# Gate and up weight quantisation moved from the vector engine to PE accumulation, with the start-up order of the scalar, tensor and vector engines rearranged around it

A Trainium2 kernel in raw Bass, reviewed for correctness before it was run.

## The reference

~~~python
import numpy as np
import jax
import jax.numpy as jnp
def _softmax(x, axis=-1):
    return jax.nn.softmax(x, axis=axis)
def _gelu(x):
    return jax.nn.gelu(x, approximate=True)
def _silu(x):
    return jax.nn.silu(x)
def _sigmoid(x):
    return jax.nn.sigmoid(x)
def _layernorm(x, axis=-1, eps=1e-05):
    m = jnp.mean(x, axis=axis, keepdims=True)
    v = jnp.var(x, axis=axis, keepdims=True)
    return (x - m) / jnp.sqrt(v + eps)
def _scatter_add(tgt, idx, src, axis=0):
    return tgt.at[idx].add(src)
def _segment_sum(src, seg, n):
    return jax.ops.segment_sum(src, seg, n)
kernel_name = 'mk_prb_d1_jaxref_r8_e799ad'
def setup_inputs(seed: int=0):
    np.random.seed(seed)
    _w = jnp.asarray
    def _L0_attn_setup():
        import jax, jax.numpy as jnp
        import numpy as np
        B, L, D = (4, 512, 128)
        PHAZOR_SCALE_START = 32.0
        PHAZOR_SCALE_END = 2048.0
        key = jax.random.key(seed)
        ks = jax.random.split(key, 7)
        x = jax.random.normal(ks[0], (B, L, D), dtype=jnp.float32)
        phazor_init_re = jax.random.normal(ks[1], (D,), dtype=jnp.float32)
        phazor_init_im = jax.random.normal(ks[2], (D,), dtype=jnp.float32)
        phazor_angle = jax.random.normal(ks[3], (D,), dtype=jnp.float32)
        ln_minus_ln_phazor_abs = jax.random.normal(ks[4], (D,), dtype=jnp.float32)
        last_conv_re = jax.random.normal(ks[5], (D,), dtype=jnp.float32)
        last_conv_im = jax.random.normal(ks[6], (D,), dtype=jnp.float32)
        ln_phazor_scale = jnp.exp(jnp.linspace(np.log(1.0 / PHAZOR_SCALE_START), np.log(1.0 / PHAZOR_SCALE_END), D)).astype(jnp.float32)
        return {'x': x, 'phazor_init_re': phazor_init_re, 'phazor_init_im': phazor_init_im, 'phazor_angle': phazor_angle, 'ln_minus_ln_phazor_abs': ln_minus_ln_phazor_abs, 'last_conv_re': last_conv_re, 'last_conv_im': last_conv_im, 'ln_phazor_scale': ln_phazor_scale}
    _L0_attn_in = _L0_attn_setup()
    def _L0_ffn_setup():
        import jax, jax.numpy as jnp
        import numpy as np
        BLOCK = 16
        _GRID = jnp.array([0.0, 0.5, 1.0, 1.5, 2.0, 3.0, 4.0, 6.0], dtype=jnp.float32)
        _MID = jnp.array([0.25, 0.75, 1.25, 1.75, 2.5, 3.5, 5.0], dtype=jnp.float32)
        def fp4_quant_dequant(x):
            shape = x.shape
            xb = x.reshape(shape[:-1] + (shape[-1] // BLOCK, BLOCK))
            scale = jnp.max(jnp.abs(xb), axis=-1, keepdims=True) / 6.0
            scale = jnp.maximum(scale, jnp.float32(1e-12))
            xn = xb / scale
            idx = jnp.searchsorted(_MID, jnp.abs(xn))
            q = _GRID[idx] * jnp.sign(xn) * scale
            return q.reshape(shape)
        def fp4_linear(x, w):
            xq = fp4_quant_dequant(x)
            wq = fp4_quant_dequant(w)
            return jnp.einsum('bsk,nk->bsn', xq, wq)
        key = jax.random.key(seed)
        k1, k2, k3, k4 = jax.random.split(key, 4)
        H, I = (128, 352)
        x = jax.random.normal(k1, (4, 512, H), dtype=jnp.float32)
        w_gate = jax.random.normal(k2, (I, H), dtype=jnp.float32) * 0.02
        w_up = jax.random.normal(k3, (I, H), dtype=jnp.float32) * 0.02
        w_down = jax.random.normal(k4, (H, I), dtype=jnp.float32) * 0.02
        return {'x': x, 'w_gate': w_gate, 'w_up': w_up, 'w_down': w_down}
    _L0_ffn_in = _L0_ffn_setup()
    _d = {'L0_attn_x': _L0_attn_in['x'], 'L0_attn_phazor_init_re': _L0_attn_in['phazor_init_re'], 'L0_attn_phazor_init_im': _L0_attn_in['phazor_init_im'], 'L0_attn_phazor_angle': _L0_attn_in['phazor_angle'], 'L0_attn_ln_minus_ln_phazor_abs': _L0_attn_in['ln_minus_ln_phazor_abs'], 'L0_attn_last_conv_re': _L0_attn_in['last_conv_re'], 'L0_attn_last_conv_im': _L0_attn_in['last_conv_im'], 'L0_attn_ln_phazor_scale': _L0_attn_in['ln_phazor_scale'], 'L0_ffn_w_gate': _L0_ffn_in['w_gate'], 'L0_ffn_w_up': _L0_ffn_in['w_up'], 'L0_ffn_w_down': _L0_ffn_in['w_down']}
    _x0 = _d['L0_attn_x']
    _d['L0_attn_x'] = jax.random.normal(jax.random.fold_in(jax.random.key(seed), 1), (4, 1024, 128), dtype=_x0.dtype)
    del _x0
    return _d
def reference(L0_attn_x, L0_attn_phazor_init_re, L0_attn_phazor_init_im, L0_attn_phazor_angle, L0_attn_ln_minus_ln_phazor_abs, L0_attn_last_conv_re, L0_attn_last_conv_im, L0_attn_ln_phazor_scale, L0_ffn_w_gate, L0_ffn_w_up, L0_ffn_w_down):
    def _L0_attn_ref(x, phazor_init_re, phazor_init_im, phazor_angle, ln_minus_ln_phazor_abs, last_conv_re, last_conv_im, ln_phazor_scale):
        import jax, jax.numpy as jnp
        import numpy as np
        B, L, D = (4, 512, 128)
        PHAZOR_SCALE_START = 32.0
        PHAZOR_SCALE_END = 2048.0
        b, length, d = x.shape
        dtype = x.dtype
        xc = x.astype(jnp.complex64)
        decay = jnp.exp(ln_minus_ln_phazor_abs)
        phazor = jnp.exp((phazor_angle * 1j - decay) * ln_phazor_scale)
        t = jnp.arange(length, dtype=jnp.float32)[:, None]
        phazor_progression = phazor[None, :] ** t
        phazor_init = phazor_init_re + 1j * phazor_init_im
        filt = phazor_progression * phazor_init[None, :]
        filter_fft = jnp.fft.fft(filt, n=2 * length, axis=0)
        x_fft = jnp.fft.fft(xc, n=2 * length, axis=1)
        conv_filter_x = jnp.fft.ifft(filter_fft[None] * x_fft, axis=1)[:, :length]
        last_conv = (last_conv_re + 1j * last_conv_im)[None, None, :]
        conv_with_past = conv_filter_x + last_conv * phazor_progression[None] * phazor[None, None, :]
        gate = 1.0 - jnp.exp(-decay * ln_phazor_scale)
        y = conv_with_past * gate
        return y.real.astype(dtype)
    def _L0_ffn_ref(x, w_gate, w_up, w_down):
        import jax, jax.numpy as jnp
        import numpy as np
        BLOCK = 16
        _GRID = jnp.array([0.0, 0.5, 1.0, 1.5, 2.0, 3.0, 4.0, 6.0], dtype=jnp.float32)
        _MID = jnp.array([0.25, 0.75, 1.25, 1.75, 2.5, 3.5, 5.0], dtype=jnp.float32)
        def fp4_quant_dequant(x):
            shape = x.shape
            xb = x.reshape(shape[:-1] + (shape[-1] // BLOCK, BLOCK))
            scale = jnp.max(jnp.abs(xb), axis=-1, keepdims=True) / 6.0
            scale = jnp.maximum(scale, jnp.float32(1e-12))
            xn = xb / scale
            idx = jnp.searchsorted(_MID, jnp.abs(xn))
            q = _GRID[idx] * jnp.sign(xn) * scale
            return q.reshape(shape)
        def fp4_linear(x, w):
            xq = fp4_quant_dequant(x)
            wq = fp4_quant_dequant(w)
            return jnp.einsum('bsk,nk->bsn', xq, wq)
        gate = fp4_linear(x, w_gate)
        y = fp4_linear(x, w_up)
        h = jax.nn.silu(gate) * y
        return fp4_linear(h, w_down)
    x = L0_attn_x
    xn = _layernorm(x, axis=-1)
    x = x + _L0_attn_ref(xn, L0_attn_phazor_init_re, L0_attn_phazor_init_im, L0_attn_phazor_angle, L0_attn_ln_minus_ln_phazor_abs, L0_attn_last_conv_re, L0_attn_last_conv_im, L0_attn_ln_phazor_scale) + _L0_ffn_ref(xn, L0_ffn_w_gate, L0_ffn_w_up, L0_ffn_w_down)
    return x
_drawn_inputs = setup_inputs
def setup_inputs(seed=0):
    import zlib
    import numpy as np
    out = dict(_drawn_inputs(seed))
    spreads = {}
    factors = {'L0_attn_last_conv_re': 53.045,
     'L0_attn_last_conv_im': 64.0,
     'L0_ffn_w_gate': 5.634,
     'L0_ffn_w_up': 5.477,
     'L0_ffn_w_down': 5.499,
     'L0_attn_phazor_init_im': 6.199,
     'L0_attn_phazor_angle': 5.148}
    for name, (base, spread) in spreads.items():
        noise = np.random.default_rng([zlib.crc32(name.encode()), seed]).standard_normal(out[name].shape)
        drawn = base * np.exp(spread * noise) if base else spread * noise
        out[name] = jnp.asarray(drawn.astype(out[name].dtype))
    for name, factor in factors.items():
        out[name] = (out[name] * factor).astype(out[name].dtype)
    return out
~~~

## The kernel before

This version passed the check below.

Parts that the change does not touch are left out, as marked.

~~~python
import math
import concourse.bass as bass
from concourse import mybir
from contextlib import ExitStack
def build(nc, x_in, params_in, w_in, out):
    F32, BF16, I32 = mybir.dt.float32, mybir.dt.bfloat16, mybir.dt.int32
    ALU = mybir.AluOpType
    ACT = mybir.ActivationFunctionType
    X_AXIS = mybir.AxisListType.X
    B, L, D = x_in.shape
    P = 128
    I = w_in.shape[1] - 6 * P
    NCH = 3
    ROWS = [min(P, I - P * c) for c in range(NCH)]
    CUT = [min(P * c, I - P) for c in range(NCH)]
    TWICE = P * (NCH - 1) - CUT[-1]
    BLK = 16
    TG = 4
    PAIR = 2
    GT = TG * P
    HALVES = L // GT
    NG = B * HALVES
    NT = B * L // P
    NP = NT // PAIR
    XB = D // BLK
    HB = I // BLK
    WB = w_in.shape[1] // BLK
    HBP = PAIR * HB
    XBG = TG * XB
    GU = 2 * NCH * P
    FIRST = 3
    TINY = 1e-12
    NUDGE = 1.0 + 2.0 ** -22
    K = 2.0 ** 22
    FLOOR = 1.5 * K
    BEND = 2.0 ** 23 / 12
    BASE = 2.0 ** 24 / 3
    ROUND = 1.5 * 2.0 ** 23
# ... lines 39 to 41 left out
    with ctx:
        def sb(name, shape, dt=F32):
            return ctx.enter_context(nc.sbuf_tensor(name, shape, dt))
        def ps(name, shape):
            return ctx.enter_context(nc.psum_tensor(name, shape, F32))
        def sem(name):
            return ctx.enter_context(nc.semaphore(name))
        x_all = sb("x_all", [P, NT, D])
        par = sb("par", [P, 7])
        w_raw = sb("w_raw", [P, WB * BLK])
        w_q = sb("w_q", [P, WB * BLK])
        w_big = sb("w_big", [P, GU], BF16)
        w_amax = sb("w_amax", [P, WB])
        w_scale = sb("w_scale", [P, WB])
        w_inv = sb("w_inv", [P, WB])
        wg_T = sb("wg_T", [P, I])
        wu_T = sb("wu_T", [P, I])
        wd_T = sb("wd_T", [P, NCH, D])
        ident = sb("ident", [P, P])
        consts = sb("consts", [P, 4])
        steps = sb("steps", [P, GT + 1], I32)
        turns = sb("turns", [P, GT + 1])
        whole = sb("whole", [P, GT + 1])
        fold = sb("fold", [P, GT + 1])
        diag = [sb(f"diag{k}", [P, P]) for k in range(3)]
        cos_t = sb("cos_t", [P, GT + 1])
        sin_t = sb("sin_t", [P, GT + 1])
        in_re = sb("in_re", [P, GT])
        in_im = sb("in_im", [P, GT])
# ... lines 71 to 104 left out
        hq_T = [sb(f"hq_T{k}", [P, NCH * P]) for k in range(3)]
        ps_u = ps("ps_u", [P, 2 * PAIR, 512])
        ps_g = ps("ps_g", [P, 512])
        ps_x = ps("ps_x", [P, 512])
        ps_h = ps("ps_h", [P, 512])
        ps_o = ps("ps_o", [P, 512])
        s_par = sem("par_loaded")
        s_w = sem("w_loaded")
        s_x = [sem(f"x_loaded{g}") for g in range(NG)]
        s_const = sem("const_columns")
        s_idz = sem("ident_zeroed")
        s_ident = sem("ident_ready")
        s_iota = sem("steps_ready")
        s_theta = sem("theta_step")
        s_dexp = sem("decay_rate_ready")
        s_vec = sem("vec_step")
        s_decay = sem("decay_and_gate_ready")
        s_dcol = sem("decay_columns_in_psum")
        s_turns = sem("turns_ready")
        s_whole = sem("whole_turns_step")
        s_frac = sem("part_turns_ready")
        s_fold = sem("folded_turns_ready")
        s_sin = sem("sine_ready")
        s_cos = sem("cosine_ready")
        s_diag = sem("diagonals_ready")
        s_tab = sem("in_table_in_psum")
        s_intab = sem("in_tables_ready")
        s_outtab = sem("out_tables_ready")
        s_init = sem("first_state_step")
        s_part = sem("turn_products")
        s_turned = sem("state_turned")
        s_wstep = sem("w_quant_step")
        s_wv = sem("w_over_scale")
        s_wabs = sem("w_abs_ready")
        s_winv = sem("w_inverses_ready")
        s_wq = sem("gate_up_quantised")
        s_dv = sem("w_down_over_scale")
        s_dsq = sem("w_down_squared")
        s_dbig = sem("w_down_big_ready")
        s_dt = sem("w_down_shifted")
        s_dr = sem("w_down_rounded")
        s_dq = sem("w_down_quantised")
        s_wT = sem("w_transposed")
        s_wTc = sem("w_T_copied")
        s_wcut = sem("w_overlap_cleared")
        s_bn = sem("moments_ready")
# ... lines 151 to 189 left out
        (V_CR, V_CI, V_ANG, V_LND, V_LASTR, V_LASTI, V_SC) = range(7)
        def blocks(ap):
            return ap.rearrange("p (b e) -> p b e", e=BLK)
        def spread(ap):
            return ap.unsqueeze(2).to_broadcast([ap.shape[0], ap.shape[1], BLK])
        def flat(t):
            return t.rearrange("p j n -> p (j n)")
        def col(n):
# ... lines 198 to 203 left out
        X_COLS = slice(HBP, HBP + XBG)
        def in_tiles(t):
            return t[:, :].rearrange("d (p j) -> d j p", j=TG)
        def slot(q):
            return ps_u[:, q % 2 * PAIR:(q % 2 + 1) * PAIR, :]
        def in_slot(q, j0=0, j1=PAIR):
            return slot(q)[:, j0:j1, 0:I]
        def slot_blocks(q, j0=0, j1=PAIR):
            return in_slot(q, j0, j1).rearrange("p j (b e) -> p j b e", e=BLK)
        def maxima(q):
            return slot(q)[:, 0, I:I + HBP + XBG]
        def sums(n, count):
            bank = (ps_h, ps_o)[n]
            return [bank[:, k * count:(k + 1) * count] for k in range(5)]
        def decay_row(q):
            return slot(q)[:, 0, 511:512].to_broadcast([P, GT])
        def pair_scales(t, j0=0, j1=PAIR):
            a = t[:, j0 * HB:j1 * HB].rearrange("p (j b) -> p j b", b=HB).unsqueeze(3)
            return a.to_broadcast([P, j1 - j0, HB, BLK])
        def x_scale(g):
            return den_x[g][:, :] if g < FIRST else den[2 * (g - 2) % 4][:, X_COLS]
        def x_inverse(g):
            return inv_x[g][:, :] if g < FIRST else inv[0][:, X_COLS]
        def with_x(q):
            return q % 2 == 0 and FIRST <= q // 2 + 2 < NG
        def hq_blocks(q, j0=0, j1=PAIR):
            return hq[q % 3][:, j0:j1, :].rearrange("p j (b e) -> p j b e", e=BLK)
        def hn_blocks(q, j0=0, j1=PAIR):
            return hn[q % 3][:, j0:j1, :].rearrange("p j (b e) -> p j b e", e=BLK)
        w_v = flat(ps_u[:, :, :])[:, 0:GU]
        LAST = NP - 1
        def parts(q):
            return ((0, PAIR),) if q < LAST else tuple((j, j + 1) for j in range(PAIR))
        def done(q, n=None):
            return q + 1 if q < LAST else LAST + 1 + (PAIR - 1 if n is None else n)
        def x_parts(g):
            return ((0, GT // 2), (GT // 2, GT)) if g == 0 else ((0, GT),)
        def x_done(g, n=1):
            return g + 1 + n
        @block.sync
        def _(sp):
            for g in range(NG):
                if g == HALVES:
                    sp.dma_start(w_raw[:, :], w_in[:, :]).then_inc(s_w, 16)
                sp.dma_start(x_all[:, g * TG:(g + 1) * TG, :], x_tiles[g]).then_inc(s_x[g], 16)
            for g in range(NG - 1):
                sp.wait_ge(s_oc, g + 1)
                sp.dma_start(out_tiles[g], x_all[:, g * TG:(g + 1) * TG, :]).then_inc(s_store, 16)
            for n, (j0, j1) in enumerate(((0, 2), (2, 3), (3, 4))):
                sp.wait_ge(s_oc, NG + n + 1)
                sp.dma_start(out_tiles[NG - 1][:, j0:j1, :],
                             x_all[:, (NG - 1) * TG + j0:(NG - 1) * TG + j1, :]).then_inc(s_store, 16)
            sp.wait_ge(s_store, 16 * (NG + 2))
        @block.gpsimd
        def _(pool):
            pool.iota(steps[:, :], pattern=[[1, GT + 1]], base=0, channel_multiplier=0).then_inc(s_iota, 1)
            pool.memset(ident[:, :], 0.0).then_inc(s_idz, 1)
            for c, value in ((base_c, BASE), (quarter_c, math.pi / 2), (round_c, ROUND), (unround_c, -ROUND)):
                pool.memset(c, value).then_inc(s_const, 1)
            pool.wait_ge(s_idz, 1)
            pool.affine_select(out=ident[:, :], in_=ident[:, :], compare_op=ALU.not_equal, fill=1.0,
                               base=0, pattern=[[-1, P]], channel_multiplier=1).then_inc(s_ident, 1)
            pool.wait_ge(s_theta, 2)
            pool.wait_ge(s_iota, 1)
# ... lines 268 to 294 left out
            def part_turns():
                pool.wait_ge(s_whole, 2)
                pool.wait_ge(s_stats, 1)
                pool.tensor_tensor(turns[:, :], turns[:, :], whole[:, :], ALU.subtract).then_inc(s_frac, 1)
            def first_state():
                pool.wait_ge(s_sin, 1)
# ... lines 301 to 305 left out
                pool.wait_ge(s_init, 4)
                pool.tensor_tensor(first_re, col(16), col(14), ALU.subtract).then_inc(s_init, 1)
                pool.tensor_tensor(first_im, col(17), col(15), ALU.add).then_inc(s_init, 1)
                pool.tensor_scalar(neg_turn, sin_t[:, GT:GT + 1], -1.0, None, ALU.mult).then_inc(s_init, 1)
            def divide_x(g, n, c0, c1):
                if g < FIRST:
                    pool.wait_ge(s_xrc, 2 * g + 2)
# ... lines 313 to 316 left out
                pool.tensor_tensor(blocks(xv[g % 3][:, c0:c1]), blocks(xn[g % 3][:, c0:c1]),
                                   spread(x_inverse(g)[:, c0 // BLK:c1 // BLK]), ALU.mult).then_inc(s_xv, 1)
            def shift_x(g, n, c0, c1):
                pool.wait_ge(s_xbig, x_done(g, n))
                pool.tensor_tensor(xt[g % 2][:, c0:c1], xbig[g % 2][:, c0:c1], xv[g % 3][:, c0:c1],
                                   ALU.subtract).then_inc(s_xt, 1)
            def shift_back_x(g, n, c0, c1):
                pool.wait_ge(s_xt, x_done(g, n))
                pool.tensor_tensor(xt[g % 2][:, c0:c1], xbig[g % 2][:, c0:c1], xt[g % 2][:, c0:c1],
                                   ALU.subtract).then_inc(s_xr, 1)
            def scale_x(g, n, c0, c1):
                pool.wait_ge(s_xr, x_done(g, n))
                pool.tensor_tensor(blocks(xv[g % 3][:, c0:c1]), blocks(xt[g % 2][:, c0:c1]),
                                   spread(x_scale(g)[:, c0 // BLK:c1 // BLK]), ALU.mult).then_inc(s_xq, 1)
            def divide_down():
                pool.wait_ge(s_winv, 1)
                pool.tensor_tensor(blocks(wd_v[:, :]), blocks(w_raw[:, GU:]), spread(w_inv[:, GU // BLK:]),
                                   ALU.mult).then_inc(s_dv, 1)
            def round_down():
                pool.wait_ge(s_dbig, 1)
                pool.tensor_tensor(wd_v[:, :], wd_big[:, :], wd_v[:, :], ALU.subtract).then_inc(s_dt, 1)
                pool.wait_ge(s_dt, 1)
                pool.tensor_tensor(wd_v[:, :], wd_big[:, :], wd_v[:, :], ALU.subtract).then_inc(s_dr, 1)
                pool.wait_ge(s_dr, 1)
                pool.tensor_tensor(blocks(w_q[:, GU:]), blocks(wd_v[:, :]), spread(w_scale[:, GU // BLK:]),
                                   ALU.mult).then_inc(s_dq, 1)
            def demodulate(g, table, u, ready, scanned, n_table):
                pool.wait_ge(s_xnTc, g + 1)
                if g == 0:
                    pool.wait_ge(s_intab, n_table)
                if g >= 2:
                    pool.wait_ge(scanned, g - 1)
# ... lines 349 to 354 left out
            def modulate(g, table, state, scanned, y, ready, n_table):
# ... lines 356 to 358 left out
                if g >= 3:
                    pool.wait_ge(s_down, TG * (g - 2))
                pool.tensor_tensor(y[g % 3][:, :], state[g % 2][:, :], table[:, :],
                                   ALU.mult).then_inc(ready, 1)
# ... lines 363 to 388 left out
            for q in range(NP):
                g = q // 2
                if q % 2 == 0:
                    if q == 2:
                        modulate_re(0)
                        modulate_im(0)
                        pool.wait_ge(s_wTc, 3)
                        pool.memset(wd_T[0:TWICE, NCH - 1, :], 0.0).then_inc(s_wcut, 1)
                    elif g > 0:
                        modulate_im(g - 1)
# ... lines 399 to 404 left out
                else:
# ... lines 406 to 416 left out
                    if g + 2 < NG:
                        shift_back_x(g + 2, 1, 0, GT)
                        scale_x(g + 2, 1, 0, GT)
                    if 0 < g < NG - 1:
                        demodulate_re(g + 1)
            pool.wait_ge(s_hn, done(LAST, 0))
            pool.wait_ge(s_hT, PAIR * (LAST - 2))
            pool.tensor_tensor(hq_blocks(LAST, 0, 1), hn_blocks(LAST, 0, 1), pair_scales(den[LAST % 4], 0, 1),
                               ALU.mult).then_inc(s_hq, 1)
        @block.scalar
        def _(act):
            act.dma_start(par[:, :], params_in[:, :]).then_inc(s_par, 16)
            act.wait_ge(s_par, 16)
            act.activation(col(0), p(V_LND), ACT.Exp).then_inc(s_dexp, 1)
            act.activation(silu[0][:, 0, 0:1], p(V_LND), ACT.Silu)
            TURN = 2 * math.pi * (1 - 2.0 ** -22)
            def whole_turns():
                act.wait_ge(s_const, 4)
                act.wait_ge(s_turns, 1)
                act.activation(whole[:, :], turns[:, :], ACT.Identity, bias=round_c).then_inc(s_whole, 1)
                act.wait_ge(s_whole, 1)
                act.activation(whole[:, :], whole[:, :], ACT.Identity, bias=unround_c).then_inc(s_whole, 1)
            def sine_and_cosine():
                act.wait_ge(s_frac, 1)
                act.activation(sin_t[:, :], turns[:, :], ACT.Sin, scale=TURN).then_inc(s_sin, 1)
                act.activation(fold[:, :], turns[:, :], ACT.Abs).then_inc(s_fold, 1)
                act.wait_ge(s_fold, 1)
                act.activation(cos_t[:, :], fold[:, :], ACT.Sin, bias=quarter_c, scale=-TURN).then_inc(s_cos, 1)
            def diagonals():
                act.wait_ge(s_ident, 1)
                act.mul(diag[0][:, :], ident[:, :], p(V_CR)).then_inc(s_diag, 1)
                act.mul(diag[1][:, :], ident[:, :], p(V_CI)).then_inc(s_diag, 1)
                act.wait_ge(s_diag, 1)
                act.mul(diag[2][:, :], diag[0][:, :], -1.0).then_inc(s_diag, 1)
            def copy_in_table(n):
                act.wait_ge(s_tab, n + 1)
                act.copy((in_re, in_im)[n][:, :], ps_o[:, :]).then_inc(s_intab, 1)
            def out_tables():
                act.wait_ge(s_decay, 1)
                act.wait_ge(s_sin, 1)
                act.wait_ge(s_cos, 1)
                act.mul(out_re[:, :], cos_t[:, 0:GT], gate).then_inc(s_outtab, 1)
                act.mul(out_im[:, :], sin_t[:, 0:GT], neg_gate).then_inc(s_outtab, 1)
            def turn_state(g):
                b = g // HALVES
# ... lines 462 to 465 left out
                if b == 0:
                    act.wait_ge(s_init, 7)
                act.mul(turned[:, b, 2:3], im, neg_turn).then_inc(s_part, 1)
                act.mul(turned[:, b, 3:4], im, cos_c).then_inc(s_part, 1)
                act.wait_ge(s_part, 2 * b + 1)
                act.activation(turned[:, b, 0:1], re, ACT.Identity, scale=cos_c,
                               bias=turned[:, b, 2:3]).then_inc(s_turned, 1)
                act.wait_ge(s_part, 2 * b + 2)
                act.activation(turned[:, b, 1:2], re, ACT.Identity, scale=sin_c,
                               bias=turned[:, b, 3:4]).then_inc(s_turned, 1)
            def decay_columns():
                act.wait_ge(s_decay, 1)
                act.wait_ge(s_wq, 1)
                act.wait_ge(s_xrc, 4)
                for q in range(2):
                    act.copy(slot(q)[:, 0, 511:512], decay).then_inc(s_dcol, 1)
            def abs_w():
                act.wait_ge(s_wv, 1)
                act.activation(w_big[:, :], w_v, ACT.Abs, scale=K).then_inc(s_wabs, 1)
            def copy_weight(n):
                src, dst = ((ps_u[:, 3, :], wg_T[:, :]), (ps_h, wu_T[:, :]), (ps_o, flat(wd_T[:, :, :])))[n]
                act.wait_ge(s_wT, n + 1)
                act.copy(dst, src[:, 0:dst.shape[1]]).then_inc(s_wTc, 1)
            def big_down():
                act.wait_ge(s_dv, 1)
                act.activation(wd_sq[:, :], wd_v[:, :], ACT.Square, scale=math.sqrt(BEND)).then_inc(s_dsq, 1)
                act.wait_ge(s_dsq, 1)
                act.activation(wd_big[:, :], wd_sq[:, :], ACT.Identity, bias=base_c).then_inc(s_dbig, 1)
            def normalise(g, j0, j1):
                if g >= 3 and j0 == 0:
                    act.wait_ge(s_xv, x_done(g - 3))
                    act.wait_ge(s_xnT, g - 2)
                    act.wait_ge(s_xam, g - 2)
                for j in range(j0, j1):
                    t = g * TG + j
                    act.activation(xn[g % 3][:, j * D:(j + 1) * D], x_all[:, t, :], ACT.Identity,
                                   scale=rstd[:, t:t + 1], bias=shift[:, t:t + 1]).then_inc(s_xn, 1)
            def big_x(g, n, c0, c1):
                act.wait_ge(s_xv, x_done(g, n))
                if g >= 1:
                    act.wait_ge(s_xbig, x_done(g - 1))
                act.activation(xsq[:, c0:c1], xv[g % 3][:, c0:c1], ACT.Square,
                               scale=math.sqrt(BEND)).then_inc(s_xsq, 1)
                act.wait_ge(s_xsq, x_done(g, n))
                if g >= 2:
                    act.wait_ge(s_xr, x_done(g - 2))
                act.activation(xbig[g % 2][:, c0:c1], xsq[:, c0:c1], ACT.Identity, bias=base_c).then_inc(s_xbig, 1)
            def copy_xnT(g):
                act.wait_ge(s_xnT, g + 1)
                if g >= 2:
                    act.wait_ge(s_ure, g - 1)
                    act.wait_ge(s_uim, g - 1)
                act.copy(in_tiles(xn_T[g % 2]), ps_x[:, :].rearrange("d (j p) -> d j p", j=TG)).then_inc(s_xnTc, 1)
            def copy_xqT(g, n, c0, c1):
                act.wait_ge(s_xqT, x_done(g, n))
                if g >= 2:
                    act.wait_ge(s_up, TG * (g - 1))
                act.copy(xq_T[g % 2][:, c0:c1], ps_x[:, c0:c1]).then_inc(s_xqTc, 1)
            def silu_tile(t):
                q, j = t // PAIR, t % PAIR
# ... lines 526 to 529 left out
            def copy_hT(t):
                act.wait_ge(s_hT, t + 1)
                if t >= 3:
                    act.wait_ge(s_down, t - 2)
                act.copy(hq_T[t % 3][:, :], ps_h[:, 0:NCH * P]).then_inc(s_hTc, 1)
            def big_h(q, n, j0, j1):
                act.wait_ge(s_hv, done(q, n))
                act.activation(big[q % 2][:, j0:j1, :], in_slot(q, j0, j1), ACT.Abs, scale=K).then_inc(s_big, 1)
            def copy_out(g):
                act.wait_ge(s_down, TG * (g + 1))
                act.copy(flat(x_all[:, g * TG:(g + 1) * TG, :]), ps_o[:, :]).then_inc(s_oc, 1)
            whole_turns()
            diagonals()
            act.wait_ge(s_stats, 1)
            normalise(0, 0, TG)
            sine_and_cosine()
            normalise(1, 0, PAIR)
            abs_w()
            for n, (c0, c1) in enumerate(x_parts(0)):
                big_x(0, n, c0, c1)
            normalise(1, PAIR, TG)
            copy_in_table(0)
            copy_weight(0)
            copy_xqT(0, 0, 0, GT // 2)
            copy_weight(1)
            decay_columns()
            silu_tile(0)
            silu_tile(1)
            copy_xqT(0, 1, GT // 2, GT)
            big_x(1, 1, 0, GT)
            silu_tile(2)
            copy_in_table(1)
            silu_tile(3)
            copy_xnT(0)
            big_h(0, 0, 0, PAIR)
            big_down()
            copy_xqT(1, 1, 0, GT)
            out_tables()
            silu_tile(4)
            act.wait_ge(s_stats, 2)
            normalise(2, 0, TG)
            for q in range(1, NP):
                g = q // 2
# ... lines 573 to 614 left out
            for t, bank in ((NT - 4, ps_o), (NT - 3, slot(LAST - 1)[:, 0, :])):
                act.wait_ge(s_down, t + 1)
                act.copy(x_all[:, t, :], bank[:, 0:D]).then_inc(s_oc, 1)
            copy_hT(NT - 1)
            for t, bank in ((NT - 2, ps_x), (NT - 1, ps_g)):
                act.wait_ge(s_down, t + 1)
                act.copy(x_all[:, t, :], bank[:, 0:D]).then_inc(s_oc, 1)
        @block.tensor
        def _(pe):
            pe.wait_ge(s_ident, 1)
            def warm(bank, n):
                for _n in range(n):
                    pe.transpose(bank[:, 0:P], ident[:, :], ident[:, :])
            def turn_weight(n):
                if n < 2:
                    pe.wait_ge(s_wq, 1)
                else:
                    pe.wait_ge(s_dq, 1)
                    pe.wait_ge(s_stats, 2)
                for c in range(NCH):
                    if n < 2:
                        dst = (ps_u[:, 3, :], ps_h)[n]
                        w = w_q[0:ROWS[c], (n * NCH + c) * D:(n * NCH + c + 1) * D]
                        m = pe.transpose(dst[:, c * P:c * P + ROWS[c]], w, ident[0:ROWS[c], 0:ROWS[c]])
                    else:
                        w = w_q[:, 2 * NCH * D + CUT[c]:2 * NCH * D + CUT[c] + P]
                        m = pe.transpose(ps_o[:, c * P:(c + 1) * P], w, ident[:, :])
                m.then_inc(s_wT, 1)
            def turn_xn(g):
                pe.wait_ge(s_xn, TG * (g + 1))
                pe.wait_ge(s_xqTc, x_done(g))
                for j in range(TG):
                    m = pe.transpose(ps_x[:, j * P:(j + 1) * P], xn[g % 3][:, j * D:(j + 1) * D], ident[:, :])
                m.then_inc(s_xnT, 1)
            def turn_xq(g, n, c0, c1):
                pe.wait_ge(s_xq, x_done(g, n))
                if g > 0:
# ... lines 652 to 657 left out
            def gate_tile(t):
                if t == 0:
                    pe.wait_ge(s_wTc, 1)
                    pe.wait_ge(s_xqTc, 1)
                elif t == PAIR:
                    pe.wait_ge(s_xqTc, 2)
                elif t % TG == 0:
                    pe.wait_ge(s_xqTc, x_done(t // TG))
                if t > 0:
                    pe.wait_ge(s_silu, t)
                pe.matmul(ps_g[:, 0:I], x_cols(t), wg_T[:, :], start=True, stop=True).then_inc(s_gate, 1)
            def up_tile(t):
                q, j = t // PAIR, t % PAIR
                if t == 0:
                    pe.wait_ge(s_wTc, 2)
                    pe.wait_ge(s_dcol, 2)
                if q >= 2 and j == 0:
                    pe.wait_ge(s_hn, done(q - 2))
                pe.matmul(slot(q)[:, j, 0:I], x_cols(t), wu_T[:, :], start=True, stop=True).then_inc(s_up, 1)
            def up_pair(q):
                for j in range(PAIR):
                    up_tile(q * PAIR + j)
            def in_table(n):
                (d0, d1) = ((diag[0], diag[1]), (diag[1], diag[2]))[n]
                if n == 0:
# ... lines 683 to 685 left out
                else:
                    pe.wait_ge(s_intab, 1)
                pe.matmul(ps_o[:, :], d0[:, :], cos_t[:, 0:GT], start=True, stop=False)
                pe.matmul(ps_o[:, :], d1[:, :], sin_t[:, 0:GT], start=False, stop=True).then_inc(s_tab, 1)
            def turn_h(t):
                q, j = t // PAIR, t % PAIR
# ... lines 692 to 712 left out
            def sum_down(t, o):
                pe.wait_ge(s_hTc, t + 1)
                if t == 0:
                    pe.wait_ge(s_wcut, 1)
                for c in range(NCH):
                    m = pe.matmul(o, hq_T[t % 3][:, c * P:(c + 1) * P], wd_T[:, c, :],
                                  start=False, stop=(c == NCH - 1))
                m.then_inc(s_down, 1)
            def out_cols(t):
                return ps_o[:, t % TG * P:(t % TG + 1) * P]
            warm(ps_o, 16)
            in_table(0)
            turn_weight(0)
            turn_xq(0, 0, 0, GT // 2)
            turn_weight(1)
            gate_tile(0)
            up_tile(0)
            gate_tile(1)
            turn_xq(0, 1, GT // 2, GT)
            up_tile(1)
            gate_tile(2)
            in_table(1)
            turn_xn(0)
            for q in range(NP):
                a, b = 2 * q - 4, 2 * q - 3
                if q < LAST:
                    gate_tile(2 * q + 3)
                if q >= 2:
                    turn_h(b)
                if q >= 4 and q % 2 == 0 and q // 2 + 1 < NG:
                    turn_xq(q // 2 + 1, 1, 0, GT)
                if q < LAST:
# ... lines 745 to 767 left out
            sum_down(a, out_cols(a))
            pe.wait_ge(s_xnTc, NG)
            pe.wait_ge(s_silu, NT)
            for n in range(PAIR):
# ... lines 772 to 778 left out
        def _(dve):
            dve.wait_ge(s_par, 16)
            dve.tensor_tensor(col(1), p(V_ANG), p(V_SC), ALU.mult).then_inc(s_theta, 1)
            dve.wait_ge(s_theta, 1)
            dve.tensor_scalar(theta, col(1), 1.0 / (2 * math.pi), None, ALU.mult).then_inc(s_theta, 1)
            n_ln = [0]
            def ln_step(ins):
                n_ln[0] += 1
                ins.then_inc(s_ln, 1)
                dve.wait_ge(s_ln, n_ln[0])
            def moments(g0, g1):
                for g in range(g0, g1):
                    dve.wait_ge(s_x[g], 16)
                    for t in range(g * TG, (g + 1) * TG):
                        m = dve.bn_stats(bn[:, t, :], x_all[:, t, :])
                m.then_inc(s_bn, 1)
            def statistics(g0, g1, n):
                ts = slice(g0 * TG, g1 * TG)
                means, rests, gaps, var, part = sums(min(g0, 1), (g1 - g0) * TG)
                dve.wait_ge(s_bn, n)
                if g0 > 0:
                    dve.wait_ge(s_intab, 2)
                n0 = n_ln[0]
                dve.tensor_reduce(means, bn[:, ts, 1:5:3], X_AXIS, ALU.add).then_inc(s_ln, 1)
                dve.tensor_reduce(rests, bn[:, ts, 2:6:3], X_AXIS, ALU.add).then_inc(s_ln, 1)
                dve.wait_ge(s_ln, n0 + 1)
                for dst in (gaps, apart[:, ts]):
                    dve.scalar_tensor_tensor(dst, means, 0.5, bn[:, ts, 1], ALU.mult, ALU.subtract).then_inc(s_ln, 1)
                dve.wait_ge(s_ln, n0 + 2)
                dve.tensor_scalar(within[:, ts], rests, 1.0 / D, 1e-5, ALU.mult, ALU.add).then_inc(s_ln, 1)
                n_ln[0] += 5
                dve.wait_ge(s_ln, n0 + 5)
                ln_step(dve.tensor_tensor(gaps, gaps, apart[:, ts], ALU.mult))
                ln_step(dve.tensor_tensor(var, gaps, within[:, ts], ALU.add))
                ln_step(dve.tensor_scalar(rstd[:, ts].bitcast(I32), var.bitcast(I32), -0.5, float(0x5f3759df),
# ... lines 814 to 818 left out
                dve.scalar_tensor_tensor(shift[:, ts], means, -0.5, rstd[:, ts], ALU.mult,
                                         ALU.mult).then_inc(s_stats, 1)
            def scale_of_w():
                dve.wait_ge(s_w, 16)
                dve.tensor_reduce(w_amax[:, :], blocks(w_raw[:, :]), X_AXIS, ALU.max,
                                  apply_absolute_value=True).then_inc(s_wstep, 1)
                dve.wait_ge(s_wstep, 1)
                dve.tensor_scalar(w_inv[:, :], w_amax[:, :], NUDGE / 6, TINY, ALU.mult, ALU.max).then_inc(s_wstep, 1)
                dve.tensor_scalar(w_scale[:, :], w_amax[:, :], 1.0 / 6 / NUDGE, TINY / NUDGE, ALU.mult,
                                  ALU.max).then_inc(s_wstep, 1)
                dve.wait_ge(s_wstep, 2)
                dve.reciprocal(w_inv[:, :], w_inv[:, :]).then_inc(s_winv, 1)
            def divide_w():
                dve.wait_ge(s_winv, 1)
                dve.tensor_tensor(blocks(w_v), blocks(w_raw[:, 0:GU]), spread(w_inv[:, 0:GU // BLK]),
                                  ALU.mult).then_inc(s_wv, 1)
            def round_w():
                dve.wait_ge(s_wabs, 1)
                dve.scalar_tensor_tensor(w_v, w_big[:, :], FLOOR, w_v, ALU.max, ALU.subtract).then_inc(s_wstep, 1)
                dve.wait_ge(s_wstep, 4)
                dve.scalar_tensor_tensor(w_v, w_big[:, :], FLOOR, w_v, ALU.max, ALU.subtract).then_inc(s_wstep, 1)
                dve.wait_ge(s_wstep, 5)
                dve.tensor_tensor(blocks(w_q[:, 0:GU]), blocks(w_v), spread(w_scale[:, 0:GU // BLK]),
                                  ALU.mult).then_inc(s_wq, 1)
            def x_amax(g, dst):
                dve.wait_ge(s_xn, TG * (g + 1))
                dve.tensor_reduce(dst, blocks(xn[g % 3][:, :]), X_AXIS, ALU.max,
                                  apply_absolute_value=True).then_inc(s_xam, 1)
            def scale_of_first_x(g):
                x_amax(g, maxima(1)[:, X_COLS])
                dve.wait_ge(s_xam, g + 1)
                dve.tensor_scalar(den_x[g][:, :], maxima(1)[:, X_COLS], NUDGE / 6, TINY * NUDGE, ALU.mult,
                                  ALU.max).then_inc(s_xrc, 1)
                dve.wait_ge(s_xrc, 2 * g + 1)
                dve.reciprocal(inv_x[g][:, :], den_x[g][:, :]).then_inc(s_xrc, 1)
# ... lines 854 to 857 left out
            def amax_h(q):
                dve.wait_ge(s_h, q + 1)
                dve.tensor_reduce(maxima(q)[:, 0:HBP].rearrange("p (j b) -> p j b", b=HB), slot_blocks(q),
                                  X_AXIS, ALU.max, apply_absolute_value=True).then_inc(s_ham, 1)
            def scales(q, x):
                n = HBP + (XBG if x else 0)
# ... lines 864 to 869 left out
                dve.tensor_scalar(den[q % 4][:, 0:n], maxima(q)[:, 0:n], NUDGE / 6, TINY * NUDGE, ALU.mult,
                                  ALU.max).then_inc(s_rc, 1)
                dve.wait_ge(s_rc, 2 * q + 1)
                dve.reciprocal(inv[q % 2][:, 0:n], den[q % 4][:, 0:n]).then_inc(s_rc, 1)
# ... lines 874 to 878 left out
            def shift_h(q, n, j0, j1):
                dve.wait_ge(s_big, done(q, n))
                dve.scalar_tensor_tensor(in_slot(q, j0, j1), big[q % 2][:, j0:j1, :], FLOOR, in_slot(q, j0, j1),
                                         ALU.max, ALU.subtract).then_inc(s_ht, 1)
            def shift_back_h(q, n, j0, j1):
                dve.wait_ge(s_ht, done(q, n))
                if q >= 3:
                    dve.wait_ge(s_hq, q - 2)
                dve.scalar_tensor_tensor(hn[q % 3][:, j0:j1, :], big[q % 2][:, j0:j1, :], FLOOR, in_slot(q, j0, j1),
                                         ALU.max, ALU.subtract).then_inc(s_hn, 1)
            def scan(g, q, n, state, u, ready, scanned, made, first):
                dve.wait_ge(ready, g + 1)
# ... lines 891 to 897 left out
                    dve.wait_ge(s_turned, g + 1)
                init = turned[:, g // HALVES, n:n + 1] if g % HALVES else first
                dve.tensor_tensor_scan(state[g % 2][:, :], decay_row(q + 1), u[g % 2][:, :], init,
                                       ALU.mult, ALU.add).then_inc(scanned, 1)
            moments(0, 2)
            statistics(0, 2, 1)
            scale_of_w()
            scale_of_first_x(0)
            divide_w()
            moments(2, 3)
            round_w()
            scale_of_first_x(1)
            moments(3, NG)
            for q in range(NP):
                g = q // 2
                if q > 0:
                    shift_h(q - 1, 0, 0, PAIR)
                    shift_back_h(q - 1, 0, 0, PAIR)
                product(q)
                amax_h(q)
                if q == 1:
                    scale_of_first_x(2)
                if with_x(q):
                    x_amax(g + 2, maxima(q)[:, X_COLS])
                scales(q, with_x(q))
                divide_h(q)
                if q == 0:
                    statistics(2, NG, 3)
                if q == 1 or q % 2 == 0 and q > 0:
                    scan(g, q, 0, g_re, u_re, s_ure, s_gre, s_yre, first_re)
                if q % 2 == 1 and q < LAST or q == LAST - 1:
                    scan(g, q, 1, g_im, u_im, s_uim, s_gim, s_yim, first_im)
            for n, (j0, j1) in enumerate(parts(LAST)):
                shift_h(LAST, n, j0, j1)
            for n, (j0, j1) in enumerate(parts(LAST)):
                shift_back_h(LAST, n, j0, j1)
            dve.wait_ge(s_hn, done(LAST))
# ... lines 935 to 937 left out
def kernel(L0_attn_x, L0_attn_phazor_init_re, L0_attn_phazor_init_im, L0_attn_phazor_angle,
# ... lines 939 to 959 left out
    aps = [nc.dram_tensor(name, a.shape, F32, kind="ExternalInput").ap() for name, a in ins.items()]
    o = nc.dram_tensor("out", x.shape, F32, kind="ExternalOutput").ap()
# ... lines 962 to 965 left out
~~~

## The change

The kernel rounds the scaled gate and up weights to the FP4 grid by adding and then subtracting a large magic number whose fp32 spacing is 0.5, 1 or 2. This version does that add and subtract in PSUM with three identity matmuls per bank (`ident` on `w_v`, `plus` and `minus` on `w_big`), so the vector engine only divides and rescales. The magic number comes from two ScalarE activations, a square and an added base, as for x and w_down. Sine, cosine, the in-tables and the second statistics pass move to slots where their engines would otherwise wait.

~~~diff
--- before.py
+++ after.py
@@ -49,16 +49,20 @@
         x_all = sb("x_all", [P, NT, D])
         par = sb("par", [P, 7])
         w_raw = sb("w_raw", [P, WB * BLK])
         w_q = sb("w_q", [P, WB * BLK])
+        w_v = sb("w_v", [P, GU])
+        w_sq = sb("w_sq", [P, GU], BF16)
         w_big = sb("w_big", [P, GU], BF16)
         w_amax = sb("w_amax", [P, WB])
         w_scale = sb("w_scale", [P, WB])
         w_inv = sb("w_inv", [P, WB])
         wg_T = sb("wg_T", [P, I])
         wu_T = sb("wu_T", [P, I])
         wd_T = sb("wd_T", [P, NCH, D])
         ident = sb("ident", [P, P])
+        plus = sb("plus", [P, P], BF16)
+        minus = sb("minus", [P, P], BF16)
         consts = sb("consts", [P, 4])
         steps = sb("steps", [P, GT + 1], I32)
         turns = sb("turns", [P, GT + 1])
         whole = sb("whole", [P, GT + 1])
@@ -113,8 +117,9 @@
         s_x = [sem(f"x_loaded{g}") for g in range(NG)]
         s_const = sem("const_columns")
         s_idz = sem("ident_zeroed")
         s_ident = sem("ident_ready")
+        s_signs = sem("signed_idents_ready")
         s_iota = sem("steps_ready")
         s_theta = sem("theta_step")
         s_dexp = sem("decay_rate_ready")
         s_vec = sem("vec_step")
@@ -134,9 +139,11 @@
         s_part = sem("turn_products")
         s_turned = sem("state_turned")
         s_wstep = sem("w_quant_step")
         s_wv = sem("w_over_scale")
-        s_wabs = sem("w_abs_ready")
+        s_wsq = sem("w_squared")
+        s_wbig = sem("w_big_ready")
+        s_wr = sem("w_rounded")
         s_winv = sem("w_inverses_ready")
         s_wq = sem("gate_up_quantised")
         s_dv = sem("w_down_over_scale")
         s_dsq = sem("w_down_squared")
@@ -211,11 +218,10 @@
         def slot_blocks(q, j0=0, j1=PAIR):
             return in_slot(q, j0, j1).rearrange("p j (b e) -> p j b e", e=BLK)
         def maxima(q):
             return slot(q)[:, 0, I:I + HBP + XBG]
-        def sums(n, count):
-            bank = (ps_h, ps_o)[n]
-            return [bank[:, k * count:(k + 1) * count] for k in range(5)]
+        def sums(count):
+            return [ps_h[:, k * count:(k + 1) * count] for k in range(5)]
         def decay_row(q):
             return slot(q)[:, 0, 511:512].to_broadcast([P, GT])
         def pair_scales(t, j0=0, j1=PAIR):
             a = t[:, j0 * HB:j1 * HB].rearrange("p (j b) -> p j b", b=HB).unsqueeze(3)
@@ -229,9 +235,12 @@
         def hq_blocks(q, j0=0, j1=PAIR):
             return hq[q % 3][:, j0:j1, :].rearrange("p j (b e) -> p j b e", e=BLK)
         def hn_blocks(q, j0=0, j1=PAIR):
             return hn[q % 3][:, j0:j1, :].rearrange("p j (b e) -> p j b e", e=BLK)
-        w_v = flat(ps_u[:, :, :])[:, 0:GU]
+        def w_bank(n):
+            return ps_u[:, n, 0:NCH * D]
+        def w_cols(n):
+            return slice(n * NCH * D, (n + 1) * NCH * D)
         LAST = NP - 1
         def parts(q):
             return ((0, PAIR),) if q < LAST else tuple((j, j + 1) for j in range(PAIR))
         def done(q, n=None):
@@ -425,8 +434,11 @@
                                ALU.mult).then_inc(s_hq, 1)
         @block.scalar
         def _(act):
             act.dma_start(par[:, :], params_in[:, :]).then_inc(s_par, 16)
+            act.wait_ge(s_ident, 1)
+            act.mul(plus[:, :], ident[:, :], 1.0).then_inc(s_signs, 1)
+            act.mul(minus[:, :], ident[:, :], -1.0).then_inc(s_signs, 1)
             act.wait_ge(s_par, 16)
             act.activation(col(0), p(V_LND), ACT.Exp).then_inc(s_dexp, 1)
             act.activation(silu[0][:, 0, 0:1], p(V_LND), ACT.Silu)
             TURN = 2 * math.pi * (1 - 2.0 ** -22)
@@ -435,12 +447,13 @@
                 act.wait_ge(s_turns, 1)
                 act.activation(whole[:, :], turns[:, :], ACT.Identity, bias=round_c).then_inc(s_whole, 1)
                 act.wait_ge(s_whole, 1)
                 act.activation(whole[:, :], whole[:, :], ACT.Identity, bias=unround_c).then_inc(s_whole, 1)
-            def sine_and_cosine():
+            def sine():
                 act.wait_ge(s_frac, 1)
                 act.activation(sin_t[:, :], turns[:, :], ACT.Sin, scale=TURN).then_inc(s_sin, 1)
                 act.activation(fold[:, :], turns[:, :], ACT.Abs).then_inc(s_fold, 1)
+            def cosine():
                 act.wait_ge(s_fold, 1)
                 act.activation(cos_t[:, :], fold[:, :], ACT.Sin, bias=quarter_c, scale=-TURN).then_inc(s_cos, 1)
             def diagonals():
                 act.wait_ge(s_ident, 1)
@@ -474,15 +487,18 @@
                 act.activation(turned[:, b, 1:2], re, ACT.Identity, scale=sin_c,
                                bias=turned[:, b, 3:4]).then_inc(s_turned, 1)
             def decay_columns():
                 act.wait_ge(s_decay, 1)
-                act.wait_ge(s_wq, 1)
+                act.wait_ge(s_wq, 2)
                 act.wait_ge(s_xrc, 4)
                 for q in range(2):
                     act.copy(slot(q)[:, 0, 511:512], decay).then_inc(s_dcol, 1)
-            def abs_w():
+            def square_w():
                 act.wait_ge(s_wv, 1)
-                act.activation(w_big[:, :], w_v, ACT.Abs, scale=K).then_inc(s_wabs, 1)
+                act.activation(w_sq[:, :], w_v[:, :], ACT.Square, scale=math.sqrt(BEND)).then_inc(s_wsq, 1)
+            def big_w():
+                act.wait_ge(s_wsq, 1)
+                act.activation(w_big[:, :], w_sq[:, :], ACT.Identity, bias=base_c).then_inc(s_wbig, 1)
             def copy_weight(n):
                 src, dst = ((ps_u[:, 3, :], wg_T[:, :]), (ps_h, wu_T[:, :]), (ps_o, flat(wd_T[:, :, :])))[n]
                 act.wait_ge(s_wT, n + 1)
                 act.copy(dst, src[:, 0:dst.shape[1]]).then_inc(s_wTc, 1)
@@ -541,24 +557,26 @@
             whole_turns()
             diagonals()
             act.wait_ge(s_stats, 1)
             normalise(0, 0, TG)
-            sine_and_cosine()
-            normalise(1, 0, PAIR)
-            abs_w()
-            for n, (c0, c1) in enumerate(x_parts(0)):
-                big_x(0, n, c0, c1)
-            normalise(1, PAIR, TG)
-            copy_in_table(0)
+            normalise(1, 0, TG)
+            (n0, (a0, a1)), (n1, (b0, b1)) = enumerate(x_parts(0))
+            square_w()
+            big_x(0, n0, a0, a1)
+            big_w()
+            big_x(0, n1, b0, b1)
+            sine()
             copy_weight(0)
             copy_xqT(0, 0, 0, GT // 2)
             copy_weight(1)
             decay_columns()
             silu_tile(0)
+            cosine()
             silu_tile(1)
             copy_xqT(0, 1, GT // 2, GT)
             big_x(1, 1, 0, GT)
             silu_tile(2)
+            copy_in_table(0)
             copy_in_table(1)
             silu_tile(3)
             copy_xnT(0)
             big_h(0, 0, 0, PAIR)
@@ -624,11 +642,20 @@
             pe.wait_ge(s_ident, 1)
             def warm(bank, n):
                 for _n in range(n):
                     pe.transpose(bank[:, 0:P], ident[:, :], ident[:, :])
+            def round_w():
+                pe.wait_ge(s_wv, 1)
+                for n in range(2):
+                    pe.matmul(w_bank(n), ident[:, :], w_v[:, w_cols(n)], start=True, stop=False)
+                pe.wait_ge(s_signs, 2)
+                pe.wait_ge(s_wbig, 1)
+                for n in range(2):
+                    pe.matmul(w_bank(n), plus[:, :], w_big[:, w_cols(n)], start=False, stop=False)
+                    pe.matmul(w_bank(n), minus[:, :], w_big[:, w_cols(n)], start=False, stop=True).then_inc(s_wr, 1)
             def turn_weight(n):
                 if n < 2:
-                    pe.wait_ge(s_wq, 1)
+                    pe.wait_ge(s_wq, n + 1)
                 else:
                     pe.wait_ge(s_dq, 1)
                     pe.wait_ge(s_stats, 2)
                 for c in range(NCH):
@@ -720,9 +747,11 @@
                 m.then_inc(s_down, 1)
             def out_cols(t):
                 return ps_o[:, t % TG * P:(t % TG + 1) * P]
             warm(ps_o, 16)
-            in_table(0)
+            pe.wait_ge(s_stats, 1)
+            warm(ps_o, 24)
+            round_w()
             turn_weight(0)
             turn_xq(0, 0, 0, GT // 2)
             turn_weight(1)
             gate_tile(0)
@@ -730,8 +759,9 @@
             gate_tile(1)
             turn_xq(0, 1, GT // 2, GT)
             up_tile(1)
             gate_tile(2)
+            in_table(0)
             in_table(1)
             turn_xn(0)
             for q in range(NP):
                 a, b = 2 * q - 4, 2 * q - 3
@@ -793,12 +823,12 @@
                         m = dve.bn_stats(bn[:, t, :], x_all[:, t, :])
                 m.then_inc(s_bn, 1)
             def statistics(g0, g1, n):
                 ts = slice(g0 * TG, g1 * TG)
-                means, rests, gaps, var, part = sums(min(g0, 1), (g1 - g0) * TG)
+                means, rests, gaps, var, part = sums((g1 - g0) * TG)
                 dve.wait_ge(s_bn, n)
                 if g0 > 0:
-                    dve.wait_ge(s_intab, 2)
+                    dve.wait_ge(s_wTc, 2)
                 n0 = n_ln[0]
                 dve.tensor_reduce(means, bn[:, ts, 1:5:3], X_AXIS, ALU.add).then_inc(s_ln, 1)
                 dve.tensor_reduce(rests, bn[:, ts, 2:6:3], X_AXIS, ALU.add).then_inc(s_ln, 1)
                 dve.wait_ge(s_ln, n0 + 1)
@@ -829,18 +859,16 @@
                 dve.wait_ge(s_wstep, 2)
                 dve.reciprocal(w_inv[:, :], w_inv[:, :]).then_inc(s_winv, 1)
             def divide_w():
                 dve.wait_ge(s_winv, 1)
-                dve.tensor_tensor(blocks(w_v), blocks(w_raw[:, 0:GU]), spread(w_inv[:, 0:GU // BLK]),
+                dve.tensor_tensor(blocks(w_v[:, :]), blocks(w_raw[:, 0:GU]), spread(w_inv[:, 0:GU // BLK]),
                                   ALU.mult).then_inc(s_wv, 1)
-            def round_w():
-                dve.wait_ge(s_wabs, 1)
-                dve.scalar_tensor_tensor(w_v, w_big[:, :], FLOOR, w_v, ALU.max, ALU.subtract).then_inc(s_wstep, 1)
-                dve.wait_ge(s_wstep, 4)
-                dve.scalar_tensor_tensor(w_v, w_big[:, :], FLOOR, w_v, ALU.max, ALU.subtract).then_inc(s_wstep, 1)
-                dve.wait_ge(s_wstep, 5)
-                dve.tensor_tensor(blocks(w_q[:, 0:GU]), blocks(w_v), spread(w_scale[:, 0:GU // BLK]),
-                                  ALU.mult).then_inc(s_wq, 1)
+            def scale_w():
+                for n in range(2):
+                    dve.wait_ge(s_wr, n + 1)
+                    dve.tensor_tensor(blocks(w_q[:, w_cols(n)]), blocks(w_bank(n)),
+                                      spread(w_scale[:, n * NCH * XB:(n + 1) * NCH * XB]),
+                                      ALU.mult).then_inc(s_wq, 1)
             def x_amax(g, dst):
                 dve.wait_ge(s_xn, TG * (g + 1))
                 dve.tensor_reduce(dst, blocks(xn[g % 3][:, :]), X_AXIS, ALU.max,
                                   apply_absolute_value=True).then_inc(s_xam, 1)
@@ -903,12 +931,13 @@
             statistics(0, 2, 1)
             scale_of_w()
             scale_of_first_x(0)
             divide_w()
-            moments(2, 3)
-            round_w()
             scale_of_first_x(1)
-            moments(3, NG)
+            moments(2, 5)
+            scale_w()
+            moments(5, NG)
+            statistics(2, NG, 3)
             for q in range(NP):
                 g = q // 2
                 if q > 0:
                     shift_h(q - 1, 0, 0, PAIR)
@@ -920,10 +949,8 @@
                 if with_x(q):
                     x_amax(g + 2, maxima(q)[:, X_COLS])
                 scales(q, with_x(q))
                 divide_h(q)
-                if q == 0:
-                    statistics(2, NG, 3)
                 if q == 1 or q % 2 == 0 and q > 0:
                     scan(g, q, 0, g_re, u_re, s_ure, s_gre, s_yre, first_re)
                 if q % 2 == 1 and q < LAST or q == LAST - 1:
                     scan(g, q, 1, g_im, u_im, s_uim, s_gim, s_yim, first_im)
~~~

## The check

The check is the build for the chip, then a run in the instruction-level simulator with its race detector on. The run must end, and the outputs must be finite and agree with the reference within bounds. The ways it can end:

A. it passes
B. a data race: two accesses to the same memory (SBUF, PSUM or DRAM) that nothing orders, a PSUM bank conflict among them
C. a semaphore race: a wait that different increments can meet, or an increment or clear that is not ordered with a wait and can change what the wait sees
D. deadlock or hang: instructions wait on each other for ever, whether the build finds the cycle, the simulator stops, or the run times out
E. NaN or inf turns up in an output or on the way
F. wrong values: finite, but they differ from the reference by more than the check allows
G. a read of memory that was never written or still holds another tile's data, or an access out of bounds
H. the build refuses the kernel: no space, an operand or instruction that the hardware rules do not allow, or a check of the builder such as low-precision accumulation
I. the chip stops the program with an error

## The review, before the run

**Numerics.** `w_big` is BASE + BEND·v², that is 2^23·(2/3 + v²/12).
- It equals 2^23 at |v| = 2 and 2^24 at |v| = 4, so the fp32 spacing is 0.5, 1 and 2 in the three ranges.
- The bf16 rounding of `w_sq` and `w_big` only moves the crossing points. At v = 1.75 the factor is 0.92, at 2.25 it is 1.09, at 3.5 it is 1.69 and at 4.5 it is 2.35. Between 1.75 and 2.25, and between 3.5 and 4.5, both neighbouring spacings give the same answer.
- The products with ±1 are exact. The PSUM add rounds once and the subtraction is exact. The accumulation order is v, +big, −big, which is the right one.
- Padded rows stay finite if padded with zeros: 0·1e12 = 0.

**PSUM banks 0 and 1.**
- `w_bank(n)` is 384 columns inside one bank, and each bank has its own group with start on `ident` and stop on `minus`.
- DVE reads bank n after `s_wr` reaches n+1, while PE may be writing the other bank.
- ACT writes column 511 of bank 0 after `act.wait_ge(s_wq, 2)`. PE reuses bank 0 after `s_dcol` 2, and bank 1 after that in program order.
- `maxima(1)` lies in bank 2 and `turn_weight(0)` writes bank 3. Neither touches these groups.

**w_q and w_scale.** `turn_weight(n)` waits `s_wq` ≥ n+1, and columns n·384 to (n+1)·384 match. `scale_w` has no `s_wstep` 3 wait for `w_scale`. However, `divide_w` waited `s_winv`, raised by a later DVE instruction. The old `round_down` on Pool relied on the same in-order completion.

**ps_h.** The second statistics pass now uses 5·24 = 120 columns of `ps_h` after `dve.wait_ge(s_wTc, 2)`, when ACT has read the up weights. The next visible writer is `turn_h`. Its data comes from DVE work later than the statistics, through `s_hn` and `s_hq`. A hidden `warm(ps_h, ...)` in the loop would break this, but none is visible.

**ps_o.** `turn_weight(2)` used to get its order behind `copy_in_table(1)` from `s_stats` 2, because the statistics waited `s_intab` 2. That link is gone. It is replaced by `s_dq` from `s_dbig`: `big_down` follows `copy_in_table(1)` on ACT, so the order holds.

**Counts.** `s_bn` still reaches 3 (moments 0–2, 2–5, 5–8). `s_stats` reaches 2, `s_signs` 2, `s_wr` 2 and `s_wq` 2. `s_wstep` now ends at 3 and nothing visible waits for more. `s_xrc` reaches 4 before `decay_columns` needs it.

**Deadlock.**
- DVE stops at `s_wr` 1, which needs `s_wbig`. That needs `big_x(0, 0)`, then `s_xv` 1, then `s_xrc` 2, which DVE has already issued. `scale_of_first_x(1)` needs `s_xn` 8, which ACT finishes before `square_w`.
- The `s_wTc` 2 wait needs `s_xv` 2, `s_frac`, the first half of xq and both weight turns.
- PE's `in_table(0)` needs cosine, which comes before `silu_tile(1)`. `gate_tile(2)` waits `s_silu` 2, so cosine is already issued. `silu_tile(2)` is fed by `gate_tile(2)`, ahead of `in_table(0)`.
- `silu_tile(3)` and `copy_xnT(0)` follow both table copies, so the Pool's `demodulate` gains no new cycle.

**Least trusted place.** The Pool prelude is not shown. `first_state` waits `s_sin`, and probably `s_cos`. Sine now follows `big_x(0, n1)` and cosine follows `silu_tile(0)`. If `first_state` stood before the divisions or before `scale_x` of the first half, Pool and ACT would wait on each other. It is first needed by the scan at q = 1, so a later place is more natural.

**Build.** About 5 KB more SBUF per partition and three more semaphores fit. Each matmul has matching operand dtypes, fp32 output and N = 384.

Chances: A 70%, B 8%, C 2%, D 11%, E 1%, F 4%, G 1%, H 3%, I 0%.

Forecast: A.

## The result

The version passed the check. It also gave the right result on a Trainium2 chip.

## An earlier try

An earlier version of this change failed with a data race:

~~~text
PsumBankConflict: PSUM bank conflict (core 0): DVE WRITE(ps_o) and the earlier PE WRITE(ps_o) both use PSUM bank 7, partitions 0-31, and nothing orders them: the earlier instruction is PE instruction #16 and engine DVE is only synchronized with PE instructions through #0. Two engines may not access one 2048-byte PSUM bank within the same 32-partition quadrant at the same time, reads included and whether or not their bytes overlap (here partitions 0-127 on PE and 0-127 on DVE): the bank is one single-ported RAM per partition and the hardware does not arbitrate. On trn2 the NEFF runs to completion and NRT reports TRAINIUM_NC_ERROR_TYPE_PSUM_COLLISION (NRT_EXEC_COMPLETED_WITH_ERR, code 1004), a colliding read can return corrupted data and a colliding Activation or DVE write is mostly dropped; measured for every pairing of a PE write, an Activation read or write and a DVE read or write in one block, clean across quadrants and across banks. Order the two with a semaphore wait, or put them on different banks. (neuron-cc's scheduler fences such pairs, in a pass concourse does not run; Tile serializes the accesses to each PSUM bank.)
[cut]
~~~

From that version to this one:

~~~diff
--- before.py
+++ after.py
@@ -213,21 +213,20 @@
             return t[:, :].rearrange("d (p j) -> d j p", j=TG)
         def slot(q):
             return ps_u[:, q % 2 * PAIR:(q % 2 + 1) * PAIR, :]
         def in_slot(q, j0=0, j1=PAIR):
             return slot(q)[:, j0:j1, 0:I]
         def slot_blocks(q, j0=0, j1=PAIR):
             return in_slot(q, j0, j1).rearrange("p j (b e) -> p j b e", e=BLK)
         def maxima(q):
             return slot(q)[:, 0, I:I + HBP + XBG]
-        def sums(n, count):
-            bank = (ps_o, ps_h)[n]
-            return [bank[:, k * count:(k + 1) * count] for k in range(5)]
+        def sums(count):
+            return [ps_h[:, k * count:(k + 1) * count] for k in range(5)]
         def decay_row(q):
             return slot(q)[:, 0, 511:512].to_broadcast([P, GT])
         def pair_scales(t, j0=0, j1=PAIR):
             a = t[:, j0 * HB:j1 * HB].rearrange("p (j b) -> p j b", b=HB).unsqueeze(3)
             return a.to_broadcast([P, j1 - j0, HB, BLK])
         def x_scale(g):
             return den_x[g][:, :] if g < FIRST else den[2 * (g - 2) % 4][:, X_COLS]
         def x_inverse(g):
             return inv_x[g][:, :] if g < FIRST else inv[0][:, X_COLS]
@@ -819,21 +818,22 @@
                 dve.wait_ge(s_ln, n_ln[0])
             def moments(g0, g1):
                 for g in range(g0, g1):
                     dve.wait_ge(s_x[g], 16)
                     for t in range(g * TG, (g + 1) * TG):
                         m = dve.bn_stats(bn[:, t, :], x_all[:, t, :])
                 m.then_inc(s_bn, 1)
             def statistics(g0, g1, n):
                 ts = slice(g0 * TG, g1 * TG)
-                means, rests, gaps, var, part = sums(min(g0, 1), (g1 - g0) * TG)
+                means, rests, gaps, var, part = sums((g1 - g0) * TG)
                 dve.wait_ge(s_bn, n)
-                dve.wait_ge(s_ident if g0 == 0 else s_wTc, 1 if g0 == 0 else 2)
+                if g0 > 0:
+                    dve.wait_ge(s_wTc, 2)
                 n0 = n_ln[0]
                 dve.tensor_reduce(means, bn[:, ts, 1:5:3], X_AXIS, ALU.add).then_inc(s_ln, 1)
                 dve.tensor_reduce(rests, bn[:, ts, 2:6:3], X_AXIS, ALU.add).then_inc(s_ln, 1)
                 dve.wait_ge(s_ln, n0 + 1)
                 for dst in (gaps, apart[:, ts]):
                     dve.scalar_tensor_tensor(dst, means, 0.5, bn[:, ts, 1], ALU.mult, ALU.subtract).then_inc(s_ln, 1)
                 dve.wait_ge(s_ln, n0 + 2)
                 dve.tensor_scalar(within[:, ts], rests, 1.0 / D, 1e-5, ALU.mult, ALU.add).then_inc(s_ln, 1)
                 n_ln[0] += 5
~~~

## Which parts matter

Each of these was run through the same check:

- the change without its part at lines 628 to 734 (from `def turn_weight(n):`) of the kernel before: deadlocked ("DeadlockException: Deadlock detected! / simulate(): machine quiescent with 54 timeline(s) still parked — deadlock: /   core 0 I-1569: parked on SemWait { wait: SyncWait { sync_type: semaphore, id: 137, ant_name: Some("w_rounded"), wait_mode: sem_ge_imm, wait_value: Some(1), wait_reg: None }, receive_overhead_ns: 7 }")

## Why

**First statistics pass.** `statistics(0, 2, 1)` runs with no wait on PE, while PE starts `warm(ps_o, 16)` on `s_ident` alone. It is safe because `sums(count)` returns columns of `ps_h`, the bank that this pass used in the kernel before too; the change moves only the second pass. The first write of `ps_h` in the visible PE code is `turn_weight(1)`. That call waits `pe.wait_ge(s_wq, n + 1)`, and DVE raises this much later.

The earlier try decides this place. It put the first pass in `ps_o` and waited for `s_ident`, which the Pool raises and which says nothing about PE's progress. The tool reported the conflict on bank 7. PE is held at `pe.wait_ge(s_stats, 1)` until that pass ends, so the earlier PE write must belong to the sixteen transposes in front of that wait. The two-hunk repair removed the conflict, and the check passed.

**Second statistics pass.** `dve.wait_ge(s_wTc, 2)` means that PE has written the up weights into `ps_h` and ACT has copied them out. The next writer that the printed code points to is `turn_h`, since `copy_hT` reads `ps_h` after `s_hT`. By reading, its data comes from DVE work placed after `statistics(2, NG, 3)`. Its own waits are in left-out lines.

**`ps_o` after the move.** `in_table(1)` waits `s_intab` 1, so ACT has copied the first table. `turn_weight(2)` waits `s_dq`, which follows `big_down`, and ACT issues that after `copy_in_table(1)`. This chain was there in the kernel before too, and it still gives the order now that the `s_intab` 2 wait in the statistics is gone.

**The PE rounding call.** One run left out the part from `def turn_weight(n):`, which contains the call `round_w()`. DVE's `scale_w` stands after `moments(2, 5)` and before the main loop. The only increments of `s_wr` come from PE's `round_w`, which in the full change stands before `turn_weight(0)`. With the call gone, nothing raises `s_wr`, and the run stopped with a wait on `w_rounded` for value 1.

That run also left `in_table(0)` at the front of PE, before `gate_tile(0)`. On ACT, `cosine()` stands after `silu_tile(0)`, which uses `gate_tile(0)`'s output. PE would then wait for the cosine while ACT, still ahead of `silu_tile(0)`, waits in `copy_weight(0)` for `turn_weight(0)`, which stands behind `in_table(0)` on PE. This second cycle is a reading, since the waits of `in_table(0)` are in left-out lines; the printed message does not show it. The same run restored the old `s_wq` 1 wait before the second weight, so it does not test that wait separately.

**Accumulation in PSUM.** Each `w_bank(n)` is 384 fp32 columns, 1536 bytes, inside its own bank. Both groups are open at once: the two `start=True` matmuls run before either group ends. The Trainium skill, PSUM — Partial Sum Buffer, says a first matmul clears the accumulate bits of its whole bank in the quadrants it writes. Two such groups in one bank would therefore lose a partial sum. Keeping the old flat 768-column layout would also have made the second half cross a bank edge (not run).

**Numbers.** The order is v, then plus big, then minus big. Big is 2^23·(2/3 + v²/12), so the spacing is 0.5 below |v| = 2, 1 up to 4 and 2 beyond. The bf16 rounding of `w_sq` and `w_big` moves the crossing points only slightly, where neighbouring spacings agree. Adding `w_v` last would leave it unrounded (not run).

**Not settled.** No run isolates the accumulation order, the separate banks, the `s_wTc` wait, or the missing direct wait on `w_scale`. Left-out lines hold further waits on Pool, ACT and PE.

## On a chip

The chip run gave the right result, so nothing shown is in dispute. By the Trainium skill, PSUM — Partial Sum Buffer, the hardware does not arbitrate bank collisions, and a wrong accumulate flag can give wrong numbers without an error. One good run shows one timing; the ordering rests on the semaphores in the code and on the race detector's pass.

## The review in hindsight

The forecast was right. The decisive steps were following `turn_weight(2)` back through `s_dq` and `big_down` to `copy_in_table(1)` after the `s_intab` 2 wait had gone, and checking that ACT has issued the cosine before PE reaches `in_table(0)`. The argument that the two PSUM groups have separate banks and that v is added first also stands.

One point is left unsaid, about a bank that this version leaves as it was in the kernel before. The `ps_h` paragraph treats only "The second statistics pass". The first pass runs with no PE wait while `warm(ps_o, 16)` may be writing, and this is where the earlier try, which had moved it to `ps_o`, failed. The review never says that keeping it in `ps_h` keeps that pass clear. Listing the PE writes that can run before `s_stats` 1 would have closed it.

The least trusted place, the Pool prelude against the later sine and cosine, was a fair doubt because those lines are left out. The pass shows no deadlock there.

## What to carry to other kernels

When start-up work moves between engines, list every PSUM bank that each engine can read or write before it waits, directly or through a chain, for the other engine that uses the bank, warm-up matmuls included. A semaphore that a third engine raises orders two other engines on a bank only where the third engine has itself waited, directly or through a chain, for the earlier access: `s_dq` does so here, while `s_ident`, raised for a ready constant, did not. When a wait is removed or its scratch bank changes, find which later reads and writes depended on it and name the chain that still orders them. Put accumulation groups that are open together in separate banks.
